# Macaron transformer block: expert feed-forward layers around rotary self-attention

A Trainium2 kernel in raw Bass, and a series of changes to it. Each change is traced through the code, then its result is given.

The kernel processes 8 batches of 1024 tokens with a gated mixture-of-experts feed-forward function and an attention function. Each function builds one list called `order`, and the tensor, scalar, vector, gpsimd and sync engines each walk that list and act on the steps that concern them. In attention every head raises latents into `OT`, rotates them into `U`, splits them into high and low parts, takes score maxima, exponentiates scores into a ring of `PT` tiles and accumulates the weighted values. PSUM holds `PO`, the score and maximum buffers `PS` and the shared bank `OT`. Nothing is synchronised automatically: `Signal` objects turn each step into a semaphore and a count, and explicit `wait_ge` calls order each buffer's writers and readers.

## The inputs

The reference program's inputs, by name, type and shape:

~~~text
L0_attn_x: float32 [8, 1024, 256]
L0_attn_w_down_q: float32 [128, 256]
L0_attn_w_down_kv: float32 [128, 256]
L0_attn_w_up_q: float32 [1024, 128]
L0_attn_w_up_k: float32 [1024, 128]
L0_attn_w_up_v: float32 [1024, 128]
L0_attn_w_out: float32 [256, 1024]
L0_attn_ln_scale: float32 [256]
L0_attn_ln_bias: float32 [256]
L0_ffn_gate_W: float32 [256, 8]
L0_ffn_W1: float32 [8, 256, 128]
L0_ffn_b1: float32 [8, 128]
L0_ffn_W2: float32 [8, 128, 256]
L0_ffn_b2: float32 [8, 256]
L0_ffn_Ws1: float32 [256, 128]
L0_ffn_bs1: float32 [128]
L0_ffn_Ws2: float32 [128, 256]
L0_ffn_bs2: float32 [256]
L0_ffn_route_scale: float32 []
~~~

## The kernel

This version passes the check below. Parts that the changes do not touch are left out, as marked.

~~~python
import concourse.bass as bass
from concourse import mybir
from contextlib import ExitStack
class Once:
    def __init__(self, eng):
        self.eng, self.seen = eng, {}
    def wait_ge(self, sem, value):
        if self.seen.get(sem.name, 0) < value:
            self.eng.wait_ge(sem, value)
            self.seen[sem.name] = value
class Signal:
    def __init__(self, sem, by=1, begun=0):
        self.sem, self.by, self.at, self.n = sem, by, {}, begun
    def expect(self, keys):
        for key in keys:
            self.n += self.by
            self.at[key if isinstance(key, tuple) else (key,)] = self.n
        return self
    def __call__(self, *key):
        return self.sem, self.at[key]
    def past(self, *key):
        return self.sem, self.at.get(key, 0)
class Banks:
    def __init__(self, n, uses):
        self.of = {use: i % n for i, use in enumerate(uses)}
        self.before = {use: uses[i - n] if i >= n else None for i, use in enumerate(uses)}
def macaron_kernel(nc, a, out):
    fp32, fp32r, bf16 = mybir.dt.float32, mybir.dt.float32r, mybir.dt.bfloat16
    ALU, ACT, AX = mybir.AluOpType, mybir.ActivationFunctionType, mybir.AxisListType
    NB, S, D = 8, 1024, 256
    T = S // 128
    E, H = 8, 128
    NE = E + 1
    G = 2 * E + 1
    GK = 32 + G
    GF0 = 64
    NP = 8
    GP = 2
    NPT = 6
    NAT = 4
    NH = 4
    NX = 3
    EPS = 1e-5
    SCALE = 0.125
    BIG = 3.0e38
    LAG = 3
    AHEAD = 3
    def rows(x, b):
        return x[b * S:(b + 1) * S, :].rearrange("(i p) d -> p i d", p=128)
    x1 = nc.dram_tensor("x1", [NB * S, D], fp32, kind="Internal").ap()
    x2 = nc.dram_tensor("x2", [NB * S, D], fp32, kind="Internal").ap()
    ctx = ExitStack()
    X0 = ctx.enter_context(nc.sbuf_tensor("X0", [128, T, D], fp32))
    Y0 = ctx.enter_context(nc.sbuf_tensor("Y0", [128, T, D], fp32))
    def once():
        return [("stats", i) for i in range(4)] + [("spread", 0), None, None] + [("norm", i) for i in range(4)]
    counts = {}
    def ffn(tag, src, dst, first_done, norms_after):
        with ExitStack() as local:
            def sb(name, shape, dt):
                return local.enter_context(nc.sbuf_tensor(tag + name, shape, dt))
            def sig(name, by=1):
                before = counts.get(name)
                counts[name] = now = Signal(before.sem if before else ctx.enter_context(nc.semaphore("f" + name)), by,
                                            before.n if before else 0)
                return now
# ... lines 67 to 70 left out
            GB = [sb(f"GB{i}", [128, E, 512], fp32) for i in range(2)]
# ... lines 72 to 76 left out
            XB = [X0] + [sb(f"XB{i}", [128, T, D], fp32) for i in range(1, NX)]
            XH = [sb(f"XH{i}", [128, 2, S], fp32r) for i in range(2)]
            XL = [sb(f"XL{i}", [128, 2, S], fp32r) for i in range(2)]
            ST, MV, RS = sb("ST", [128, T, 6], fp32), sb("MV", [128, T, 2], fp32), sb("RS", [128, T], fp32)
            HALF = sb("HALF", [128, T], fp32)
            EG, SC = sb("EG", [128, T * E], fp32), sb("SC", [128, T, E], fp32)
# ... lines 83 to 85 left out
            DN, WA, WB = sb("DN", [128, T], fp32), sb("WA", [128, T], fp32), sb("WB", [128, T], fp32)
            GF = sb("GF", [128, T, E], fp32)
            G2 = sb("G2", [128, T, GF0 + E], fp32r)
            GT = [sb(f"GT{i}", [GK, S], fp32r) for i in range(2)]
            GR = [sb(f"GR{i}", [GF0 + E, S], fp32) for i in range(2)]
            GD = [nc.dram_tensor(f"{tag}GD{i}", [E, S], fp32, kind="Internal").ap() for i in range(2)]
            HB = [sb(f"HB{i}", [128, 512], fp32) for i in range(NH)]
            GF32 = [sb(f"GF32{i}", [128, 512], fp32) for i in range(NH)]
            GH = [sb(f"GH{i}", [128, 512], fp32r) for i in range(NH)]
            GL = [sb(f"GL{i}", [128, 512], fp32r) for i in range(NH)]
            PO = local.enter_context(nc.psum_tensor(tag + "PO", [128, 1024], fp32))
            PS = [local.enter_context(nc.psum_tensor(f"{tag}PS{i}", [128, 512], fp32)) for i in range(2)]
            PM = [local.enter_context(nc.psum_tensor(f"{tag}PM{i}", [128, 512], fp32)) for i in range(4)]
            units = [(b, t, e) for b in range(NB) for t in range(2) for e in range(NE)]
            N = len(units)
            last_unit = {b: 18 * b + 17 for b in range(NB)}
            def prepare(b):
                normed = [s and (s[0], b, 0, s[1]) for s in once()] if b or not first_done else []
                picks = [("pick", b, i) for i in range(8)]
                return (normed + [None] + [("turn", b, t, c) for t in range(2) for c in range(2)] + [None]
                        + [("logit", b, t) for t in range(2)] + [None, ("choose", b)] + picks
                        + [None] * 4 + [("gates", b)])
            def after():
                again = [s and (s[0], NB, r, s[1]) for r in range(2) for s in once()]
                return [None] * (2 * LAG + 2) + [("next", 0), None, None] + again if norms_after else []
# ... lines 111 to 132 left out
            def named(*names):
                return [step for step in order if step[0] in names]
# ... lines 135 to 156 left out
            def gate_ready(n):
                return gated(n) if units[n][2] < E else acted(n)
            wide = Banks(3, [s for s in order if s[0] in ("turn", "up")])
            wides = PS + PM[3:]
            narrow = Banks(3, [u for s in named("logit", "choose", "gates")
                               for u in ([s] if s[0] != "gates" else [s + (0,), s + (1,)])])
            def freed(use):
                if use[0] == "turn":
                    return low(*use[1:])
                if use[0] == "up":
                    return acted(use[1])
                if use[0] == "logit":
                    return logit_out(*use[1:])
                if use[0] == "choose":
                    return sigm(use[1])
                return gate_out(use[1], use[2])
            def tensor(pe):
                def take(ring, use):
                    if ring.before[use]:
                        pe.wait_ge(*freed(ring.before[use]))
                    return ring.of[use]
                for step in order:
# ... lines 179 to 229 left out
                    elif name == "down":
# ... lines 231 to 235 left out
                        for i in range(4):
                            o, tok = PO[:, i * D:(i + 1) * D], slice(i * 128, (i + 1) * 128)
                            if n and e == 0 and i % 2 == 0:
                                before = units[n - 1]
                                pe.wait_ge(*added(before[0], before[1], i // 2))
                            pe.eng.matmul(o, GH[n % NH][:, tok], W2h[:, cols], start=e == 0 and i % 2 == 0, stop=False,
                                          skip_group_check=True)
# ... lines 243 to 246 left out
                        if e == NE - 1:
                            pe.wait_ge(*gate_out(b, 1))
                            for i in range(4):
                                tok = slice(t * 512 + i * 128, t * 512 + (i + 1) * 128)
                                pe.eng.matmul(PO[:, i * D:(i + 1) * D], GT[b % 2][:, tok], b2s[:, :], start=False,
                                              stop=True, skip_group_check=True).then_inc(biased.sem)
            def scalar(act):
                act.wait_ge(*small(5))
                act.wait_ge(*pool_w("zero"))
                act.eng.activation(gWp[:, :, 0:E], gWf[:, :].rearrange("p (c e) -> p c e", c=2), ACT.Copy).then_inc(act_w.sem)
                for step in order:
# ... lines 258 to 266 left out
                    elif name == "turn":
# ... lines 268 to 271 left out
                        act.eng.activation(XH[b % 2][:, c, t * 512:(t + 1) * 512], wides[wide.of[step]][:, :],
                                           ACT.Copy).then_inc(high.sem)
                    elif name == "logit":
                        _, b, t = step
# ... lines 276 to 279 left out
                    elif name == "choose":
                        _, b = step
                        act.wait_ge(*lined(b))
                        act.wait_ge(*picked.past(b - 1))
                        act.eng.activation(EG[:, :], PM[narrow.of[step]][:, 0:T * E], ACT.Exp, scale=-1.0).then_inc(sigm.sem)
                    elif name == "gates":
                        _, b = step
                        for t in range(2):
                            bank, sl = PM[narrow.of[step + (t,)]], slice(t * 512, (t + 1) * 512)
                            act.wait_ge(*gate_t(b, t))
                            if b > 1:
                                act.wait_ge(*biased(b - 2, 1, 3))
                                act.wait_ge(*landed[t](b - 2))
                            act.eng.activation(GR[b % 2][GF0:, sl], bank[GF0:GF0 + E, :], ACT.Copy).then_inc(gate_out.sem)
                            act.eng.activation(GT[b % 2][:, sl], bank[0:GK, :], ACT.Copy).then_inc(gate_out.sem)
                    elif name == "up":
                        n = step[1]
# ... lines 297 to 307 left out
            def vector(dve):
                def then(ins):
                    ins.then_inc(picked.sem)
                    then.done += 1
                    dve.wait_ge(picked.sem, then.done)
                then.done = picked(0)[1] - 26
                def wide_of(x):
                    return x[:, :].unsqueeze(2).broadcast_to([128, T, E])
                descending = desc[:, :].unsqueeze(1).broadcast_to([128, T, E])
                for step in order:
# ... lines 318 to 323 left out
                    elif name in ("stats", "spread", "norm"):
                        _, b, r, i = step
                        X = Y0 if r else X0 if b == NB else XB[b % NX]
# ... lines 327 to 356 left out
                    elif name == "turn":
                        _, b, t, c = step
                        sl = slice(t * 512, (t + 1) * 512)
                        dve.wait_ge(*high(b, t, c))
                        dve.eng.tensor_tensor(XL[b % 2][:, c, sl], wides[wide.of[step]][:, :], XH[b % 2][:, c, sl],
                                              ALU.subtract).then_inc(low.sem)
# ... lines 363 to 402 left out
                    elif name == "gate":
                        n = step[1]
                        b, t, e = units[n]
                        if e < E:
# ... lines 407 to 409 left out
                            dve.eng.tensor_tensor(GF32[n % NH][:, :], HB[n % NH][:, :], GB[t][:, e, :],
                                                  ALU.mult).then_inc(gated.sem)
                    elif name == "down":
                        n = step[1]
# ... lines 414 to 454 left out
            def sync(sp):
                def load(b):
                    sp.wait_ge(*stored[b % NX].past(b - NX))
                    sp.eng.dma_start(XB[b % NX][:, :, :], rows(src, b)).then_inc(loaded[b % NX].sem, 16)
# ... lines 459 to 467 left out
                for step in order:
                    name = step[0]
                    if name == "gates":
                        _, b = step
                        for t in range(2):
# ... lines 473 to 476 left out
                            for e in range(E):
                                sp.wait_ge(*spread[t][e].past(b - 2))
                            sp.eng.dma_start(GD[b % 2][:, sl], GR[b % 2][GF0:GF0 + E, sl]).then_inc(landed[t].sem, 16)
                        for t in range(2):
                            sl = slice(t * 512, (t + 1) * 512)
# ... lines 482 to 504 left out
            def _(eng):
                tensor(Once(eng))
            @block.scalar
            def _(eng):
                scalar(Once(eng))
            @block.vector
            def _(eng):
                vector(Once(eng))
            @block.gpsimd
            def _(eng):
                gpsimd(Once(eng))
            @block.sync
            def _(eng):
                sync(Once(eng))
    def attention(src, dst):
        with ExitStack() as local:
            def sb(name, shape, dt):
                return local.enter_context(nc.sbuf_tensor("at" + name, shape, dt))
            def sig(name, by=1):
                return Signal(ctx.enter_context(nc.semaphore("at" + name)), by)
            WD = [sb("WDq", [128, 2 * 128], fp32), sb("WDkv", [128, 2 * 128], fp32)]
            WU = [sb("WQ", [128, S], fp32), sb("WK", [128, S], fp32)]
            WV, WO = sb("WV", [128, S], fp32), sb("WO", [128, NP * D], fp32)
            COS, SIN = sb("COS", [128, S], fp32), sb("SIN", [128, S], fp32)
            lns = sb("lns", [128, 4], fp32)
            ident, identb, ones = sb("ident", [128, 128], fp32), sb("identb", [128, 128], bf16), sb("ones", [128, 64], fp32)
            XB, Y = [X0, sb("XB1", [128, T, D], fp32)], Y0
            ST, MV, RS = sb("ST", [128, T, 6], fp32), sb("MV", [128, T, 2], fp32), sb("RS", [128, T], fp32)
            HALF = sb("HALF", [128, T], fp32)
            C = [[sb(f"CQ{i}", [128, S], fp32), sb(f"CKV{i}", [128, S], fp32)] for i in range(2)]
            HT = sb("HT", [128, 2, 512], fp32)
            U = sb("U", [128, 2, S], fp32)
            R = [sb(f"R{i}", [128, 512], fp32) for i in range(2)]
            VT = [sb(f"VT{i}", [128, 512], fp32) for i in range(2)]
            QH, QL, KH, KL = ([sb(f"{x}{i}", [128, S], fp32r) for i in range(2)] for x in ("QH", "QL", "KH", "KL"))
            SH, ONE = sb("SH", [128, S], fp32r), sb("ONE", [128, 128], fp32r)
            V = [sb(f"V{i}", [128, T, 128], fp32) for i in range(2)]
            PT = [sb(f"PT{i}", [128, 2, 512], fp32) for i in range(NPT)]
            ACC = [sb(f"ACC{t}", [128, 2, 512], fp32) for t in range(2)]
            RSUM, RQ = sb("RSUM", [128, S], fp32), sb("RQ", [128, 16], fp32)
            RD = [nc.dram_tensor(f"atRD{i}", [2, S], fp32, kind="Internal").ap() for i in range(2)]
            AT = sb("AT", [128, NAT, S], fp32)
            NM, MF = sb("NM", [128, T, 2, 2], fp32), sb("MF", [128, T, 2], fp32)
            MC = sb("MC", [128, T, 2, 64], bf16)
            PO = local.enter_context(nc.psum_tensor("atPO", [128, 512], fp32))
            PS = [local.enter_context(nc.psum_tensor(f"atPS{i}", [128, 2, 512], fp32)) for i in range(3)]
            OT = local.enter_context(nc.psum_tensor("atOT", [128, 512], fp32))
            HI = [slice(0, 64), slice(64, 128)]
            NN = NB * NP
            PER = 8
            begin, early, late, end = {}, {}, {}, {}
            def at(table, m, period, *steps):
                table.setdefault(PER * (m - 1) + period, []).extend(steps)
            TURNS = [(-20, late), (-19, late), (-12, late), (-11, late), (-8, early), (-8, late), (-7, late), (-5, early)]
            for m in range(NN):
                b, p = divmod(m, NP)
                if p == 0:
                    uses = [(name, b, t, i) for t in range(2) for name in ("turn", "latent") for i in range(2)]
                    for (period, table), use in zip(TURNS, uses):
                        at(table if b else early, m, period if b else -5, use)
                    if b:
                        again = [s and (s[0], b, r, s[1]) for r in range(2) for s in once()]
                        for i, step in enumerate(again):
                            at(end, m, -40 + i * 16 // len(again), *([step] if step else []))
                for k, (i, t) in enumerate(((0, 0), (1, 0), (1, 1), (0, 1))):
                    at(early, m, k - 4, ("raise", m, i, t))
                    at(end, m, k - 3, ("rotate", m, i, t))
                at(end, m, 0, ("high", m, 1))
                at(end, m, 1, ("high", m, 0), ("klow", m))
                at(early, m, 1, ("value", m, 0))
                at(early, m, 2, ("value", m, 1))
                at(end, m, 2, ("qlow", m))
                for t in range(2):
                    at(begin, m, 7 + 4 * t, ("minus", m, t))
                    at(late, m, 7 + 4 * t, ("row", m, t))
                    at(late, m, 14 + 4 * t, ("sum", m, t))
                at(end, m, 18, ("invert", m))
                at(end, m, 19, ("inverse", m), ("broadcast", m))
                at(end, m, 21, ("divide", m, 0), ("divide", m, 1))
                if p % GP == GP - 1:
                    for u, (period, table) in enumerate([(24, early), (24, late), (25, late), (27, early)]):
                        at(table, m, period, ("outward", m, u))
            for i, step in enumerate([("next", 0), None, None] + [s and (s[0], NB, 0, s[1]) for s in once()]):
                at(end, NN - 4, i, *([step] if step else []))
            order = []
            for g in range(-PER * 2, PER * NN + 3 * PER):
                n, r = divmod(g, PER)
                t, pair = r // 4, (2 * (r % 4), 2 * (r % 4) + 1)
                scores = [("score", n, t, j) for j in pair] if 0 <= n < NN else []
                n1, r1 = divmod(g - 1, PER)
                attends = [("attend", n1, r1 // 4, 2 * (r1 % 4) + i) for i in range(2)] if 0 <= n1 < NN else []
                m, q = divmod(g - 3, PER)
                mosts = [("most", m + 1, q, i) for i in range(2)] if 0 <= m + 1 < NN else []
                order += begin.get(g, []) + scores + mosts + early.get(g, []) + attends
                order += [("gather",) + s[1:] for s in attends if s[3]] + late.get(g, []) + end.get(g, [])
            def events(*names):
                return [step[1:] for step in order if step[0] in names]
            SEQ = {(0, 0): 0, (1, 0): 1, (1, 1): 2, (0, 1): 3}
            LAST = {0: (1, 0), 1: (0, 1)}
            heads, halves = [(n,) for n in range(NN)], [(n, t) for n in range(NN) for t in range(2)]
            small, ups, outs = sig("w0", 16).expect(range(4)), sig("w1", 16).expect(range(4)), sig("w2", 16).expect(range(2))
            loaded = [sig(f"ld{i}", 16).expect([(b,) for b in range(i, NB, 2) if b]) for i in range(2)]
            stored = [sig(f"st{i}", 16).expect([(b,) for b in range(i, NB, 2)]) for i in range(2)]
            made = sig("made").expect(range(7))
            stats, means = (sig(x).expect([s[:2] for s in events("spread")]) for x in ("stats", "means"))
            scales = sig("scales", 2).expect([s[:2] for s in events("spread")])
            normed = sig("normed").expect([s[:2] for s in events("norm") if s[2] == 3])
# ... lines 612 to 631 left out
            def group(n):
                return n - n % GP + GP - 1
            def earlier(n, t, j, by):
                k = (2 * n + t) * T + j - by
                return (k // T // 2, k // T % 2, k % T) if k >= 0 else None
            def swap_of(n, i, t):
                at_ = SEQ[i, t]
                before = [x for x, y in SEQ.items() if y == (at_ - 2) % 4][0]
                return at_ % 2, ((n, *before) if at_ >= 2 else (n - 1, *before) if n else None)
            others = [s for s in order if s[0] in ("turn", "latent", "raise", "value", "row", "sum", "outward")]
            other_before = dict(zip(others[1:], others))
            FREED = {"turn": hidden, "latent": latent_out, "raise": cosine, "value": value_out,
                     "row": row_out, "sum": sum_out, "outward": added}
            ring = Banks(3, [s for s in order if s[0] in ("score", "most")])
            def tensor(pe):
                def free(use):
                    before = other_before.get(use)
                    if before:
                        pe.wait_ge(*FREED[before[0]](*before[1:]))
                def take(use):
                    before = ring.before[use]
                    if before:
                        pe.wait_ge(*(grown if before[0] == "score" else most_out)(*before[1:]))
                    return PS[ring.of[use]]
                for step in order:
                    name = step[0]
                    if name == "turn":
                        _, b, t, c = step
                        free(step)
                        if b:
# ... lines 662 to 674 left out
                    elif name == "raise":
# ... lines 676 to 678 left out
                        pe.wait_ge(*latent_out(b, 1, 1))
                        pe.wait_ge(*ups(3))
                        for c in range(2):
                            ins = pe.eng.matmul(OT[HI[c], :], WU[i][:, p * 128 + 64 * c:p * 128 + 64 * c + 64],
                                                C[b % 2][i][:, t * 512:(t + 1) * 512], start=True, stop=True)
                        ins.then_inc(raised.sem)
                    elif name == "value":
                        _, n, t = step
# ... lines 687 to 690 left out
                        for i in range(4):
                            for c in range(2):
                                tok = (4 * t + i) * 128 + 64 * c
                                ins = pe.eng.matmul(OT[HI[c], i * 128:(i + 1) * 128], C[b % 2][1][:, tok:tok + 64],
                                                    WV[:, p * 128:(p + 1) * 128], start=True, stop=True)
                        ins.then_inc(valued.sem)
                    elif name == "most":
                        _, n, q, t = step
                        bank = take(step)
                        pe.wait_ge(*high(n, 1))
                        pe.wait_ge(*high(n, 0))
                        for h in range(2):
                            ins = pe.eng.matmul(bank[:, h, :], QH[n % 2][HI[h], q * 128:(q + 1) * 128],
                                                KH[n % 2][HI[h], t * 512:(t + 1) * 512], start=True, stop=True)
                        ins.then_inc(most.sem)
                    elif name == "row":
                        _, n, t = step
                        free(step)
                        pe.wait_ge(*minus(n, t))
                        pe.wait_ge(*made(6))
                        for q in range(4):
                            for c in range(2):
                                ins = pe.eng.matmul(OT[HI[c], q * 128:(q + 1) * 128], MC[:, 4 * t + q, c, :],
                                                    identb[:, :], start=True, stop=True)
                        ins.then_inc(row.sem)
                    elif name == "score":
                        _, n, t, j = step
                        sl, keys = slice(t * 512, (t + 1) * 512), slice(j * 128, (j + 1) * 128)
                        bank = take(step)
                        pe.wait_ge(*high(n, 1))
                        pe.wait_ge(*high(n, 0))
                        pe.wait_ge(*klow(n))
                        pe.wait_ge(*qlow(n))
                        pe.wait_ge(*row_out(n, t))
                        pairs = ((KL[n % 2][:, keys], QH), (KH[n % 2][:, keys], QL), (KH[n % 2][:, keys], QH), (ONE[:, :], None))
                        for k, (kk, qq) in enumerate(pairs):
                            q = qq[n % 2] if qq else SH
                            for h in range(2):
                                ins = pe.eng.matmul(bank[:, h, :], kk[HI[h], :], q[HI[h], sl], start=k == 0, stop=k == 3)
                        ins.then_inc(score.sem)
                    elif name == "attend":
                        _, n, t, j = step
                        pe.wait_ge(*value_out(n, j // 4))
                        if j == 0 and (n or t):
                            pe.wait_ge(*(attend_out(n, 0) if t else attend_out(n - 1, 1)))
                        pe.wait_ge(*grown(n, t, j))
                        k = (2 * n + t) * T + j
                        for h in range(2):
# ... lines 739 to 763 left out
            def scalar(act):
                for step in order:
                    name = step[0]
                    if name == "turn":
# ... lines 768 to 772 left out
                        act.eng.activation(HT[:, c, :], OT[:, :], ACT.Identity,
                                           scale=lns[:, c:c + 1], bias=lns[:, 2 + c:3 + c]).then_inc(hidden.sem)
                    elif name == "latent":
                        _, b, t, i = step
# ... lines 777 to 780 left out
                    elif name == "raise":
                        _, n, i, t = step
                        k, before = swap_of(n, i, t)
                        act.wait_ge(*raised(n, i, t))
                        if before:
                            act.wait_ge(*swapped[k](*before))
                        act.eng.activation(R[k][:, :], OT[:, :], ACT.Copy).then_inc(raw.sem)
                    elif name == "high":
                        _, n, i = step
                        act.wait_ge(*rotated(n, i, 0))
                        act.wait_ge(*rotated(n, i, 1))
                        act.wait_ge(*score.past(n - 2, 1, T - 1))
                        act.eng.activation((KH if i else QH)[n % 2][:, :], U[:, i, :], ACT.Copy).then_inc(high.sem)
                    elif name == "value":
                        _, n, t = step
# ... lines 796 to 799 left out
                    elif name == "row":
                        _, n, t = step
                        act.wait_ge(*row(n, t))
                        act.wait_ge(*score.past(n - 1, t, T - 1))
                        act.eng.activation(SH[:, t * 512:(t + 1) * 512], OT[:, :], ACT.Copy).then_inc(row_out.sem)
                    elif name == "score":
                        _, n, t, j = step
                        act.wait_ge(*score(n, t, j))
                        before = earlier(n, t, j, NPT)
                        if before:
                            act.wait_ge(*attended(*before))
                            act.wait_ge(*gathered(before[0], before[1], max(before[2], 1)))
                        k = (2 * n + t) * T + j
                        act.eng.activation(PT[k % NPT][:, :, :], PS[ring.of[step]][:, :, :], ACT.Exp, scale=SCALE).then_inc(grown.sem)
                    elif name == "attend":
                        _, n, t, j = step
                        if j == T - 1:
                            act.wait_ge(*attended(n, t, j))
                            if n >= NAT:
                                act.wait_ge(*outward(group(n - NAT), 3))
# ... lines 820 to 825 left out
            def vector(dve):
                for step in order:
                    name = step[0]
                    if name in ("stats", "spread", "norm"):
                        _, b, r, i = step
                        X = Y if r else X0 if b == NB else XB[b % 2]
# ... lines 832 to 845 left out
                        else:
                            dve.wait_ge(*scales(b, r))
                            dve.wait_ge(*(residue(b) if r else turned(b - 1, 1, 1)))
                            for k in (2 * i, 2 * i + 1):
                                ins = dve.eng.tensor_scalar(Y[:, k, :], X[:, k, :], MV[:, k, 0:1], RS[:, k:k + 1],
                                                            ALU.subtract, ALU.mult)
                            if i == 3:
                                ins.then_inc(normed.sem)
                    elif name == "raise":
                        _, n, i, t = step
                        sl = slice(t * 512, (t + 1) * 512)
                        dve.wait_ge(*raw(n, i, t))
                        dve.wait_ge(*ups(3))
                        dve.wait_ge(*high.past(n - 1, i))
                        dve.wait_ge(*(klow if i else qlow).past(n - 1))
                        dve.eng.tensor_tensor(U[:, i, sl], OT[:, :], COS[:, sl], ALU.mult).then_inc(cosine.sem)
                    elif name == "rotate":
                        _, n, i, t = step
                        sl = slice(t * 512, (t + 1) * 512)
                        k, before = swap_of(n, i, t)
                        dve.wait_ge(*swapped[k](n, i, t))
                        dve.eng.tensor_tensor(VT[k][:, :], VT[k][:, :], SIN[:, sl], ALU.mult).then_inc(sined.sem)
                        dve.wait_ge(*sined(n, i, t))
                        dve.wait_ge(*cosine(n, i, t))
                        dve.eng.tensor_tensor(U[:, i, sl], U[:, i, sl], VT[k][:, :], ALU.add).then_inc(rotated.sem)
                    elif name == "qlow":
                        _, n = step
                        dve.wait_ge(*high(n, 0))
                        dve.wait_ge(*score.past(n - 2, 1, T - 1))
                        dve.eng.tensor_tensor(QL[n % 2][:, :], U[:, 0, :], QH[n % 2][:, :], ALU.subtract).then_inc(qlow.sem)
                    elif name == "most":
                        _, n, q, t = step
                        dve.wait_ge(*most(n, q, t))
                        dve.wait_ge(*minus.past(n - 1, q // 4))
                        dve.eng.tensor_reduce(NM[:, q, t, :], PS[ring.of[step]][:, :, :], AX.X, ALU.max, negate=True).then_inc(most_out.sem)
                    elif name == "minus":
                        _, n, t = step
                        some = slice(4 * t, 4 * t + 4)
                        dve.wait_ge(*most_out(n, 4 * t + 3, 1))
                        dve.wait_ge(*row.past(n - 1, t))
                        dve.wait_ge(*made(6))
                        dve.eng.tensor_tensor(MF[:, some, :], NM[:, some, 0, :], NM[:, some, 1, :], ALU.min).then_inc(minus.sem)
                        dve.wait_ge(minus.sem, minus(n, t)[1] - 2)
                        dve.eng.tensor_copy(MC[:, some, :, 0], MF[:, some, :]).then_inc(minus.sem)
# ... lines 890 to 895 left out
                    elif name == "divide":
# ... lines 897 to 899 left out
                        dve.wait_ge(*attend_out(n, t))
                        dve.eng.tensor_tensor(o, o, RSUM[:, t * 512:(t + 1) * 512], ALU.mult).then_inc(divided.sem)
                    elif name == "outward":
                        _, n, u = step
# ... lines 904 to 911 left out
            def gpsimd(pool):
# ... lines 913 to 923 left out
                for step in order:
                    name = step[0]
                    if name == "spread":
# ... lines 927 to 929 left out
                        pool.wait_ge(scales.sem, scales(b, r)[1] - 1)
                        pool.eng.tensor_tensor(RS[:, :], RS[:, :], HALF[:, :], ALU.pow).then_inc(scales.sem)
                        if r:
                            X = XB[b % 2]
                            pool.wait_ge(*normed(b, 0))
                            pool.eng.tensor_tensor(X[:, :, :], X[:, :, :], Y[:, :, :], ALU.add).then_inc(residue.sem)
                    elif name == "klow":
                        _, n = step
                        pool.wait_ge(*high(n, 1))
                        pool.wait_ge(*score.past(n - 2, 1, T - 1))
                        pool.eng.tensor_tensor(KL[n % 2][:, :], U[:, 1, :], KH[n % 2][:, :], ALU.subtract).then_inc(klow.sem)
                    elif name == "gather":
                        _, n, t, j = step
                        k = (2 * n + t) * T + j
                        pool.wait_ge(*grown(n, t, j))
                        pool.wait_ge(*summed.past(n - 1, t))
                        if j > 1:
                            pool.wait_ge(*gathered(n, t, j - 1))
                        begun = PT[(k - 1) % NPT] if j == 1 else ACC[t]
                        pool.eng.tensor_tensor(ACC[t][:, :, :], begun[:, :, :], PT[k % NPT][:, :, :], ALU.add).then_inc(gathered.sem)
            def sync(sp):
                def load(b):
                    sp.wait_ge(*stored[b % 2].past(b - 2))
                    sp.eng.dma_start(XB[b % 2][:, :, :], rows(src, b)).then_inc(loaded[b % 2].sem, 16)
                for x, name in ((ident, "ident"), (lns, "ln"), (WD[0], "wdq"), (WD[1], "wdkv")):
                    sp.eng.dma_start(x[:, :], a[name]).then_inc(small.sem, 16)
                for x, name in ((WU[0], "wq"), (WU[1], "wk"), (COS, "cos"), (SIN, "sin")):
                    sp.eng.dma_start(x[:, :], a[name]).then_inc(ups.sem, 16)
                for x, name in ((WV, "wv"), (WO, "wo")):
                    sp.eng.dma_start(x[:, :], a[name]).then_inc(outs.sem, 16)
                load(1)
                for step in order:
                    name = step[0]
                    if name == "raise":
                        _, n, i, t = step
                        k, before = swap_of(n, i, t)
                        sp.wait_ge(*raw(n, i, t))
                        if before:
                            sp.wait_ge(*rotated(*before))
                        for x in range(2):
                            sp.eng.dma_start(VT[k][1 - x:128:2, :], R[k][x:128:2, :]).then_inc(swapped[k].sem, 16)
                    elif name == "invert":
                        _, n = step
                        sp.wait_ge(*sum_out(n, 1))
                        for h in range(2):
                            line = RSUM[64 * h:64 * h + 1, :].rearrange("o (p i) -> o p i", i=16)
                            sp.eng.dma_start(RQ[HI[h], :], line).then_inc(columns.sem, 16)
                    elif name == "inverse":
                        _, n = step
                        sp.wait_ge(*inverse(n))
                        sp.wait_ge(*broadcast.past(n - 2))
                        for h in range(2):
                            line = RD[n % 2][h:h + 1, :].rearrange("o (p i) -> (o p) i", i=16)
                            sp.eng.dma_start(line, RQ[HI[h], :]).then_inc(lines.sem, 16)
                    elif name == "broadcast":
                        _, n = step
                        sp.wait_ge(*lines(n))
                        for h in range(2):
                            sp.eng.dma_start(RSUM[HI[h], :], RD[n % 2][h:h + 1, :].broadcast_to([64, S])).then_inc(broadcast.sem, 16)
                    elif name == "outward":
                        _, n, u = step
# ... lines 991 to 1006 left out
def _tables(np):
    inv = 1.0 / 10000.0 ** (np.arange(0, 64, 2, dtype=np.float32) / 64)
    freqs = np.outer(np.arange(1024, dtype=np.float32), inv)
    cos = np.concatenate([np.cos(freqs), np.cos(freqs)], -1)[:, ::2]
    sin = np.concatenate([np.sin(freqs), np.sin(freqs)], -1)[:, ::2]
    dim = np.arange(128) % 64 // 2
    sign = np.where(np.arange(128) % 2 == 0, -1.0, 1.0).astype(np.float32)
    return cos[:, dim].T.astype(np.float32), (sin[:, dim].T * sign[:, None]).astype(np.float32)
def kernel(**inputs):
# ... lines 1016 to 1024 left out
    def chunks(w):
        return w.reshape(-1, 128, w.shape[1]).transpose(1, 0, 2).reshape(128, -1)
# ... lines 1027 to 1053 left out
    for name, x in arrays.items():
        x = np.ascontiguousarray(x)
        maps["in_" + name] = x
        args[name] = nc.dram_tensor("in_" + name, x.shape, _mybir.dt.from_np(x.dtype), kind="ExternalInput").ap()
    out = nc.dram_tensor("out_0", (8192, 256), _mybir.dt.float32, kind="ExternalOutput").ap()
# ... lines 1059 to 1062 left out
~~~

## The check

Each version is built for the chip and then run in the instruction-level simulator with its race detector on. The run must end, and the outputs must be finite and agree with the reference within bounds. A version can fail by a data race (a PSUM bank conflict among them), a semaphore race, a deadlock, NaN or inf, wrong values, a read of memory that it has not written, or a refusal by the build. The simulator fills memory that was never written with NaN and refuses most reads of bytes that still belong to an earlier tile.

## Change 1, to the kernel above

~~~diff
--- before.py
+++ after.py
@@ -568,6 +568,7 @@
                             at(end, m, -40 + i * 16 // len(again), *([step] if step else []))
                 for k, (i, t) in enumerate(((0, 0), (1, 0), (1, 1), (0, 1))):
                     at(early, m, k - 4, ("raise", m, i, t))
+                    at(begin, m, k - 3, ("sine", m, i, t))
                     at(end, m, k - 3, ("rotate", m, i, t))
                 at(end, m, 0, ("high", m, 1))
                 at(end, m, 1, ("high", m, 0), ("klow", m))
@@ -648,6 +649,8 @@
                     before = other_before.get(use)
                     if before:
                         pe.wait_ge(*FREED[before[0]](*before[1:]))
+                        if before[0] == "raise":
+                            pe.wait_ge(*raw(*before[1:]))
                 def take(use):
                     before = ring.before[use]
                     if before:
@@ -863,8 +866,6 @@
                         _, n, i, t = step
                         sl = slice(t * 512, (t + 1) * 512)
                         k, before = swap_of(n, i, t)
-                        dve.wait_ge(*swapped[k](n, i, t))
-                        dve.eng.tensor_tensor(VT[k][:, :], VT[k][:, :], SIN[:, sl], ALU.mult).then_inc(sined.sem)
                         dve.wait_ge(*sined(n, i, t))
                         dve.wait_ge(*cosine(n, i, t))
                         dve.eng.tensor_tensor(U[:, i, sl], U[:, i, sl], VT[k][:, :], ALU.add).then_inc(rotated.sem)
@@ -933,6 +934,12 @@
                             X = XB[b % 2]
                             pool.wait_ge(*normed(b, 0))
                             pool.eng.tensor_tensor(X[:, :, :], X[:, :, :], Y[:, :, :], ALU.add).then_inc(residue.sem)
+                    elif name == "sine":
+                        _, n, i, t = step
+                        k, before = swap_of(n, i, t)
+                        pool.wait_ge(*ups(3))
+                        pool.wait_ge(*swapped[k](n, i, t))
+                        pool.eng.tensor_tensor(VT[k][:, :], VT[k][:, :], SIN[:, t * 512:(t + 1) * 512], ALU.mult).then_inc(sined.sem)
                     elif name == "klow":
                         _, n = step
                         pool.wait_ge(*high(n, 1))
~~~

The multiply of VT[k] by SIN moves from vector's "rotate" step to a new "sine" step on gpsimd, and free in tensor also waits for raw after a "raise". Two things are to be checked: whether gpsimd can reach each "sine" in its program order without a cycle of waits through swapped, sined and rotated, and whether VT[k] stays untouched by other engines between swapped and sined.

"sine" is entered in `begin` at period k - 3, its "raise" in `early` at k - 4 and its "rotate" in `end` at k - 3. `order` places `begin` first and `end` last in a period, so every engine meets raise, sine and rotate in that sequence. The swapped that gpsimd awaits comes from sync's raise step, which waits for raw of the same step and for rotated of the raise two places back in `SEQ`. Within a head that rotate ends period k - 5; for the first two raises it lies in the previous head. All these waits point backwards in `order`, so no circle can close.

Two DMAs of 16 fill VT[k]. gpsimd waits for them and for `ups(3)`, which is 64 and covers all four loads including SIN, then multiplies and raises sined once per rotate. vector adds VT[k] only after `sined(n, i, t)`, and sync refills that slot only after rotated of its previous user. Nothing else touches VT[k] in between. The added raw wait in `free` is already implied, since vector waits for raw before cosine.

Verdict: it passes the check.

Result: the version passed the check.

## Change 2, to the kernel above

~~~diff
--- before.py
+++ after.py
@@ -561,19 +561,22 @@
                 if p == 0:
                     uses = [(name, b, t, i) for t in range(2) for name in ("turn", "latent") for i in range(2)]
                     for (period, table), use in zip(TURNS, uses):
-                        at(table if b else early, m, period if b else -5, use)
+                        at(table if b else early, m, period if b else -4, use)
                     if b:
                         again = [s and (s[0], b, r, s[1]) for r in range(2) for s in once()]
                         for i, step in enumerate(again):
-                            at(end, m, -40 + i * 16 // len(again), *([step] if step else []))
-                for k, (i, t) in enumerate(((0, 0), (1, 0), (1, 1), (0, 1))):
-                    at(early, m, k - 4, ("raise", m, i, t))
-                    at(end, m, k - 3, ("rotate", m, i, t))
-                at(end, m, 0, ("high", m, 1))
-                at(end, m, 1, ("high", m, 0), ("klow", m))
+                            at(end, m, -38 + i * 16 // len(again), *([step] if step else []))
+                at(early, m, -3, ("raise", m, 0, 0))
+                at(early, m, -2, ("raise", m, 1, 0))
+                at(end, m, -2, ("rotate", m, 0, 0))
+                at(early, m, -1, ("raise", m, 1, 1))
+                at(end, m, -1, ("rotate", m, 1, 0))
+                at(early, m, 0, ("raise", m, 0, 1))
+                at(end, m, 0, ("rotate", m, 1, 1))
                 at(early, m, 1, ("value", m, 0))
+                at(end, m, 1, ("high", m, 1), ("rotate", m, 0, 1))
                 at(early, m, 2, ("value", m, 1))
-                at(end, m, 2, ("qlow", m))
+                at(end, m, 2, ("high", m, 0), ("klow", m), ("qlow", m))
                 for t in range(2):
                     at(begin, m, 7 + 4 * t, ("minus", m, t))
                     at(late, m, 7 + 4 * t, ("row", m, t))
~~~

The attention schedule shifts the "raise", "rotate", "high" and "klow" steps, the first batch's turns and the later batches' normalisation to later periods. Two things are to be checked: whether both rotated halves of U precede each "high", and that step the first "most", in every engine's order, and whether the R and VT alternation in swap_of still matches the order of raises and rotates without a cycle.

For i = 1 the rotates end periods -1 and 0, and `("high", m, 1)` ends period 1. For i = 0 they end periods -2 and 1, and `("high", m, 0)` ends period 2, followed by "klow" and "qlow". The first "most" has q = 0 at g - 3 = 8(m - 1), which is period 3, and the first score is at period 8. The next head's first raise is at period 5 of this one, after `U` was last read. Each use therefore follows its producer in the common `order`.

`SEQ` still gives places 0 to 3 the slots 0, 1, 0, 1. Raises stand at -3, -2, -1, 0 and rotates at -2, -1, 0, 1, in that same sequence. A raise waits for swapped and rotated of the place two back, whose rotate ended the period before; for places 0 and 1 it ended at -8 or -7. No wait points forward.

The first batch's turns at -4 precede the raise at -3. Later batches have 22 entries, so the last norm is at -38 + 15 = -23, before the first turn at -20, and the last latent is at -5.

Verdict: it passes the check.

Result: the version passed the check.

## Change 3, on top of change 1

~~~diff
--- before.py
+++ after.py
@@ -857,7 +857,7 @@
                     elif name == "raise":
                         _, n, i, t = step
                         sl = slice(t * 512, (t + 1) * 512)
-                        dve.wait_ge(*raw(n, i, t))
+                        dve.wait_ge(*raised(n, i, t))
                         dve.wait_ge(*ups(3))
                         dve.wait_ge(*high.past(n - 1, i))
                         dve.wait_ge(*(klow if i else qlow).past(n - 1))
~~~

The vector engine's "raise" step now waits for raised instead of raw before it multiplies OT by COS into U. Two things are to be checked: whether scalar's copy of OT into R and vector's read of OT may run without order between them, and whether the next matmul into OT waits for both raw and cosine.

`OT` is `[128, 512]` in fp32, 2048 bytes per partition, which is one PSUM bank over all 128 partitions. At a "raise" scalar waits for `raised(n, i, t)` and copies `OT` into R[k]. vector now also waits for `raised(n, i, t)` and multiplies `OT` by COS. Its other waits are `ups(3)`, a load, and `past` waits on head n - 1, which are 0 for the first head. scalar's extra wait concerns an earlier swap and is absent for the first raise. So one matmul's increment releases both engines, and no line orders scalar's read against vector's.

That both only read does not help. The Trainium skill's page "PSUM — Partial Sum Buffer" states that two engines on one bank and quadrant at once collide, scalar reads against vector reads included, and that the reads can return wrong data.

After a "raise", `free` waits for cosine and for raw, so the next matmul into `OT` does follow both readers. That protects the bank from its writer only. The two readers collide at the first raise.

Verdict: it fails with a data race.

Result: the version failed with a data race.

~~~text
PsumBankConflict: PSUM bank conflict (core 0): DVE READ(atOT) and the earlier Activation READ(atOT) both use PSUM bank 7, partitions 0-31, and nothing orders them: the earlier instruction is Activation instruction #389 and engine DVE is only synchronized with Activation instructions through #388. Two engines may not access one 2048-byte PSUM bank within the same 32-partition quadrant at the same time, reads included and whether or not their bytes overlap (here partitions 0-127 on Activation and 0-127 on DVE): the bank is one single-ported RAM per partition and the hardware does not arbitrate. On trn2 the NEFF runs to completion and NRT reports TRAINIUM_NC_ERROR_TYPE_PSUM_COLLISION (NRT_EXEC_COMPLETED_WITH_ERR, code 1004), a colliding read can return corrupted data and a colliding Activation or DVE write is mostly dropped; measured for every pairing of a PE write, an Activation read or write and a DVE read or write in one block, clean across quadrants and across banks. Order the two with a semaphore wait, or put them on different banks. (neuron-cc's scheduler fences such pairs, in a pass concourse does not run; Tile serializes the accesses to each PSUM bank.)
[cut]
~~~

## Change 4, on top of change 2

~~~diff
--- before.py
+++ after.py
@@ -547,7 +547,8 @@
             NM, MF = sb("NM", [128, T, 2, 2], fp32), sb("MF", [128, T, 2], fp32)
             MC = sb("MC", [128, T, 2, 64], bf16)
             PO = local.enter_context(nc.psum_tensor("atPO", [128, 512], fp32))
-            PS = [local.enter_context(nc.psum_tensor(f"atPS{i}", [128, 2, 512], fp32)) for i in range(3)]
+            PS = [local.enter_context(nc.psum_tensor(f"atPS{i}", [128, 2, 512], fp32)) for i in range(2)]
+            MX = local.enter_context(nc.psum_tensor("atMX", [128, 2, 512], fp32))
             OT = local.enter_context(nc.psum_tensor("atOT", [128, 512], fp32))
             HI = [slice(0, 64), slice(64, 128)]
             NN = NB * NP
@@ -555,7 +556,7 @@
             begin, early, late, end = {}, {}, {}, {}
             def at(table, m, period, *steps):
                 table.setdefault(PER * (m - 1) + period, []).extend(steps)
-            TURNS = [(-20, late), (-19, late), (-12, late), (-11, late), (-8, early), (-8, late), (-7, late), (-5, early)]
+            TURNS = [(-19, late), (-12, late), (-11, late), (-8, late), (-7, late), (-5, early), (-4, early), (-4, late)]
             for m in range(NN):
                 b, p = divmod(m, NP)
                 if p == 0:
@@ -585,7 +586,7 @@
                 at(end, m, 19, ("inverse", m), ("broadcast", m))
                 at(end, m, 21, ("divide", m, 0), ("divide", m, 1))
                 if p % GP == GP - 1:
-                    for u, (period, table) in enumerate([(24, early), (24, late), (25, late), (27, early)]):
+                    for u, (period, table) in enumerate([(24, late), (25, late), (27, early), (28, early)]):
                         at(table, m, period, ("outward", m, u))
             for i, step in enumerate([("next", 0), None, None] + [s and (s[0], NB, 0, s[1]) for s in once()]):
                 at(end, NN - 4, i, *([step] if step else []))
@@ -598,7 +599,7 @@
                 attends = [("attend", n1, r1 // 4, 2 * (r1 % 4) + i) for i in range(2)] if 0 <= n1 < NN else []
                 m, q = divmod(g - 3, PER)
                 mosts = [("most", m + 1, q, i) for i in range(2)] if 0 <= m + 1 < NN else []
-                order += begin.get(g, []) + scores + mosts + early.get(g, []) + attends
+                order += begin.get(g, []) + mosts[:1] + scores + mosts[1:] + early.get(g, []) + attends
                 order += [("gather",) + s[1:] for s in attends if s[3]] + late.get(g, []) + end.get(g, [])
             def events(*names):
                 return [step[1:] for step in order if step[0] in names]
@@ -645,7 +646,7 @@
             other_before = dict(zip(others[1:], others))
             FREED = {"turn": hidden, "latent": latent_out, "raise": cosine, "value": value_out,
                      "row": row_out, "sum": sum_out, "outward": added}
-            ring = Banks(3, [s for s in order if s[0] in ("score", "most")])
+            most_before = {s: before for before, s in zip(events("most"), events("most")[1:])}
             def tensor(pe):
                 def free(use):
                     before = other_before.get(use)
@@ -699,11 +700,12 @@
                         ins.then_inc(valued.sem)
                     elif name == "most":
                         _, n, q, t = step
-                        bank = take(step)
+                        if step[1:] in most_before:
+                            pe.wait_ge(*most_out(*most_before[step[1:]]))
                         pe.wait_ge(*high(n, 1))
                         pe.wait_ge(*high(n, 0))
                         for h in range(2):
-                            ins = pe.eng.matmul(bank[:, h, :], QH[n % 2][HI[h], q * 128:(q + 1) * 128],
+                            ins = pe.eng.matmul(MX[:, h, :], QH[n % 2][HI[h], q * 128:(q + 1) * 128],
                                                 KH[n % 2][HI[h], t * 512:(t + 1) * 512], start=True, stop=True)
                         ins.then_inc(most.sem)
                     elif name == "row":
@@ -719,7 +721,10 @@
                     elif name == "score":
                         _, n, t, j = step
                         sl, keys = slice(t * 512, (t + 1) * 512), slice(j * 128, (j + 1) * 128)
-                        bank = take(step)
+                        bank = PS[j % 2]
+                        before = earlier(n, t, j, 2)
+                        if before:
+                            pe.wait_ge(*grown(*before))
                         pe.wait_ge(*high(n, 1))
                         pe.wait_ge(*high(n, 0))
                         pe.wait_ge(*klow(n))
@@ -813,7 +818,7 @@
                             act.wait_ge(*attended(*before))
                             act.wait_ge(*gathered(before[0], before[1], max(before[2], 1)))
                         k = (2 * n + t) * T + j
-                        act.eng.activation(PT[k % NPT][:, :, :], PS[ring.of[step]][:, :, :], ACT.Exp, scale=SCALE).then_inc(grown.sem)
+                        act.eng.activation(PT[k % NPT][:, :, :], PS[j % 2][:, :, :], ACT.Exp, scale=SCALE).then_inc(grown.sem)
                     elif name == "attend":
                         _, n, t, j = step
                         if j == T - 1:
@@ -880,7 +885,7 @@
                         _, n, q, t = step
                         dve.wait_ge(*most(n, q, t))
                         dve.wait_ge(*minus.past(n - 1, q // 4))
-                        dve.eng.tensor_reduce(NM[:, q, t, :], PS[ring.of[step]][:, :, :], AX.X, ALU.max, negate=True).then_inc(most_out.sem)
+                        dve.eng.tensor_reduce(NM[:, q, t, :], MX[:, :, :], AX.X, ALU.max, negate=True).then_inc(most_out.sem)
                     elif name == "minus":
                         _, n, t = step
                         some = slice(4 * t, 4 * t + 4)
~~~

The three-way PS ring becomes two PS buffers for scores and a separate MX for maxima, and turns, outward steps and the first "most" of each period move. Two things are to be checked: whether every rewrite of PS[j % 2] or MX waits for the grown or most_out of that buffer's last read, and whether the moved turns and latents still precede their batch's first "raise" without a cycle.

With k = (2n + t) * 8 + j, the score k - 2 has the same j % 2, because T is 8. tensor waits for its grown, which scalar raises after reading `PS[j % 2]`; only k = 0 and 1 have no predecessor. Every "most" writes `MX`, and every one but the first waits for most_out of the preceding "most", kept in `most_before`, which vector raises after its reduction of `MX`. The banks are 1 for PO, 4 for PS, 2 for MX and 1 for OT, eight in all. Moving one "most" before the scores leaves the sequence within each family unchanged, and neither step calls `take`.

The eight uses keep their sequence. The first turn is at -19, after the last norm at -23, and the last latent is in `late` at -4, before the raise in `early` at -3. The first batch has all eight in `early` at -4. `others` is rebuilt from `order`, so each `free` waits on an earlier use. The last outward, at 28, lies at 8n - 4 for even n, before the "attend" of head n at 8n + 4 that waits for it. All these waits point backwards.

Verdict: it passes the check.

Result: the version passed the check.

## Change 5, on top of change 4

~~~diff
--- before.py
+++ after.py
@@ -556,7 +556,7 @@
             begin, early, late, end = {}, {}, {}, {}
             def at(table, m, period, *steps):
                 table.setdefault(PER * (m - 1) + period, []).extend(steps)
-            TURNS = [(-19, late), (-12, late), (-11, late), (-8, late), (-7, late), (-5, early), (-4, early), (-4, late)]
+            TURNS = [(-20, late), (-19, late), (-12, late), (-11, late), (-8, early), (-8, late), (-7, late), (-5, early)]
             for m in range(NN):
                 b, p = divmod(m, NP)
                 if p == 0:
@@ -652,11 +652,6 @@
                     before = other_before.get(use)
                     if before:
                         pe.wait_ge(*FREED[before[0]](*before[1:]))
-                def take(use):
-                    before = ring.before[use]
-                    if before:
-                        pe.wait_ge(*(grown if before[0] == "score" else most_out)(*before[1:]))
-                    return PS[ring.of[use]]
                 for step in order:
                     name = step[0]
                     if name == "turn":
~~~

The TURNS table returns to its earlier periods, and the helper take is deleted from attention's tensor function. Two things are to be checked: whether each batch's "turn" and "latent" steps at these periods fall after its last "norm" and before its first "raise" in every engine's order, and whether no remaining step in that function calls take or needs the wait it made.

The uses run turn, turn, latent, latent for t = 0 and again for t = 1. They now stand at -20, -19, -12, -11, then -8 `early`, -8 `late`, -7 and -5. The normalisation has 22 entries starting at -38, so its last "norm" ends period -38 + 15 = -23, before the first turn. The last latent, in `early` at -5, precedes the first "raise" at -3, which waits for `latent_out(b, 1, 1)`. The first batch ignores the table and uses -4. Both latents of t = 0 come before the turns of t = 1 that rewrite `HT`. `others` is derived from the new `order`, so each use of `OT` still waits for the reader of the use before it, and that reader is earlier for every engine.

The body of `take` names `ring`, which the version it starts from no longer defines, so no step there can be calling it. "score" picks `PS[j % 2]` and waits for grown of two scores earlier. "most" writes `MX` and waits for most_out of the previous maximum. Those two lines make the waits for PSUM reuse, so the deletion removes no ordering.

Verdict: it passes the check.

Result: the version passed the check.

## Change 6, to the kernel above

~~~diff
--- before.py
+++ after.py
@@ -716,7 +716,10 @@
                     elif name == "score":
                         _, n, t, j = step
                         sl, keys = slice(t * 512, (t + 1) * 512), slice(j * 128, (j + 1) * 128)
-                        bank = take(step)
+                        bank = PS[j % 2]
+                        before = earlier(n, t, j, 2)
+                        if before:
+                            pe.wait_ge(*grown(*before))
                         pe.wait_ge(*high(n, 1))
                         pe.wait_ge(*high(n, 0))
                         pe.wait_ge(*klow(n))
~~~

In tensor, the "score" step takes its bank as PS[j % 2] and waits for the grown of two scores earlier, in place of calling take. Two things are to be checked: whether the bank that the score matmuls write is the one scalar reads as PS[ring.of[step]], and whether the grown wait covers every earlier reader of that bank, including the "most" reductions.

`ring` numbers scores and maxima together in `order`, modulo 3. Maxima of head 0 start at g = -5, two per period, so ten of them precede the scores at g = 0. Score (0, 0, 0) has index 10, and scalar reads it from PS[1]. tensor now writes that score to PS[0], since j = 0. Score (0, 0, 1) then goes to PS[1]; `earlier` returns None for it, and its remaining waits were already met by the first score, so tensor runs straight on. scalar's Exp of the first score waits only for the first increment of score. It reads PS[1] while the second score's matmuls may be writing there, and no line orders the two. The Trainium skill's page "PSUM — Partial Sum Buffer" makes this an error on the chip too.

The grown wait also misses the maxima. Score (0, 0, 2) rewrites PS[0], which most (0, 5, 0) with index 12 filled, without waiting for its most_out. That is met later, because this score first waits for grown of the very Exp that collides.

Verdict: it fails with a data race.

Result: the version failed with a data race.

~~~text
PsumBankConflict: PSUM bank conflict (core 0): Activation READ(atPS1) and the earlier PE WRITE(atPS1) both use PSUM bank 3, partitions 0-31, and nothing orders them: the earlier instruction is PE instruction #3071 and engine Activation is only synchronized with PE instructions through #3068. Two engines may not access one 2048-byte PSUM bank within the same 32-partition quadrant at the same time, reads included and whether or not their bytes overlap (here partitions 0-127 on PE and 0-127 on Activation): the bank is one single-ported RAM per partition and the hardware does not arbitrate. On trn2 the NEFF runs to completion and NRT reports TRAINIUM_NC_ERROR_TYPE_PSUM_COLLISION (NRT_EXEC_COMPLETED_WITH_ERR, code 1004), a colliding read can return corrupted data and a colliding Activation or DVE write is mostly dropped; measured for every pairing of a PE write, an Activation read or write and a DVE read or write in one block, clean across quadrants and across banks. Order the two with a semaphore wait, or put them on different banks. (neuron-cc's scheduler fences such pairs, in a pass concourse does not run; Tile serializes the accesses to each PSUM bank.)
[cut]
~~~

## Change 7, on top of change 1

~~~diff
--- before.py
+++ after.py
@@ -649,8 +649,6 @@
                     before = other_before.get(use)
                     if before:
                         pe.wait_ge(*FREED[before[0]](*before[1:]))
-                        if before[0] == "raise":
-                            pe.wait_ge(*raw(*before[1:]))
                 def take(use):
                     before = ring.before[use]
                     if before:
@@ -866,6 +864,8 @@
                         _, n, i, t = step
                         sl = slice(t * 512, (t + 1) * 512)
                         k, before = swap_of(n, i, t)
+                        dve.wait_ge(*swapped[k](n, i, t))
+                        dve.eng.tensor_tensor(VT[k][:, :], VT[k][:, :], SIN[:, sl], ALU.mult).then_inc(sined.sem)
                         dve.wait_ge(*sined(n, i, t))
                         dve.wait_ge(*cosine(n, i, t))
                         dve.eng.tensor_tensor(U[:, i, sl], U[:, i, sl], VT[k][:, :], ALU.add).then_inc(rotated.sem)
~~~

The vector engine's "rotate" step again waits for swapped and multiplies VT[k] by SIN, free loses its raw wait, and gpsimd's "sine" step is unchanged. Two things are to be checked: whether each swapped VT[k] is multiplied by SIN exactly once, with sined raised as often as its waits count, and whether cosine alone ensures that scalar has read OT before its next matmul.

At "sine" gpsimd waits for `swapped[k](n, i, t)`, multiplies VT[k] by SIN in place and raises sined. At "rotate" vector now waits for the same swapped, multiplies the same VT[k] by SIN in place and raises sined as well. Each swapped tile is therefore multiplied twice, and sined rises by two per rotate where the version it starts from raised it once.

For the first raise, (0, 0, 0), both engines are released by the same two DMAs into VT[0]. gpsimd waits for nothing that vector raises after its multiply, and vector does not wait for sined until it has issued that multiply. gpsimd's read of VT[0] is thus unordered against vector's write of it. The later sined wait does not separate them. Even run one after the other, the product would carry SIN squared.

The removed line in `free` costs nothing. vector still has `dve.wait_ge(*raw(n, i, t))` before the cosine multiply, so cosine implies that scalar has read `OT`. The race is on VT[0].

Verdict: it fails with a data race.

Result: the version failed with a data race.

~~~text
RaceCondition: Single-core race (core 0)
READ(atVT0) without proper synchronization with prior op WRITE(atVT0) which is DVE instruction #645, but this READ is only synchronized with DVE instructions through #642.
Prior Instruction I-32367 : DVE TensorTensor wait:S[atswap0]>=32 out=[dt.float32@atVT0_set:[[512, 128], [1, 512]]] in=[dt.float32@atVT0_set:[[512, 128], [1, 512]], dt.float32@atSIN_set:[[1024, 128], [1, 512]]] op=AluOpType.mult  update:S[atsined]++1
Current Instruction I-38648 :  PL TensorTensor wait:S[atswap0]>=32 out=[dt.float32@atVT0_set:[[512, 128], [1, 512]]] in=[dt.float32@atVT0_set:[[512, 128], [1, 512]], dt.float32@atSIN_set:[[1024, 128], [1, 512]]] op=AluOpType.mult  update:S[atsined]++1
~~~
